# A change to a kernel

A Trainium2 kernel in raw Bass. Each change is traced through the code before it is run; then its result is given, and at the end why.

## The inputs

From the reference program:

~~~python
kernel_name = 'mk_gps_d1_gnn_r32_48c606'
~~~

The reference program's inputs, by name, type and shape:

~~~text
x: float32 [3125, 256]
src: int32 [50000]
dst: int32 [50000]
L0_gnn_W: float32 [256, 256]
L0_gnn_b: float32 [256]
L0_gnn_a_src: float32 [1, 8, 32]
L0_gnn_a_trg: float32 [1, 8, 32]
L0_mix_w_qkv: float32 [768, 256, 5]
L0_mix_bn_gamma: float32 [768]
L0_mix_bn_beta: float32 [768]
L0_mix_w_dw: float32 [768, 1, 5]
L0_mix_w_pw: float32 [768, 32, 1]
L0_mix_w_res: float32 [256, 512, 1]
L0_mix_b_res: float32 [256]
L0_ffn_Wr: float32 [256, 8]
L0_ffn_br: float32 [8]
L0_ffn_W1: float32 [8, 256, 256]
L0_ffn_b1: float32 [8, 256]
L0_ffn_g1: float32 [8, 256]
L0_ffn_be1: float32 [8, 256]
L0_ffn_m1: float32 [8, 256]
L0_ffn_v1: float32 [8, 256]
L0_ffn_W2: float32 [8, 256, 256]
L0_ffn_b2: float32 [8, 256]
L0_ffn_g2: float32 [8, 256]
L0_ffn_be2: float32 [8, 256]
L0_ffn_m2: float32 [8, 256]
L0_ffn_v2: float32 [8, 256]
L0_ffn_Wo: float32 [8, 256, 256]
L0_ffn_bo: float32 [8, 256]
~~~

## The kernel

This version passes the check below. Parts that the changes do not touch are left out, as marked.

~~~python
import math
from contextlib import ExitStack
import numpy as np
import concourse.bass as bass
from concourse import mybir
F32 = mybir.dt.float32
F32R = mybir.dt.float32r
BF16 = mybir.dt.bfloat16
I32 = mybir.dt.int32
I16 = mybir.dt.int16
ALU = mybir.AluOpType
ACT = mybir.ActivationFunctionType
AX = mybir.AxisListType
P = 128
N = 3125
E = 50000
F = 256
KC = F // P
H = 8
DH = F // H
NT = -(-N // P)
LASTN = N - (NT - 1) * P
NPAD = NT * P
HW = F + 2 * H
ROW = F + H
XP = F + 2
C2 = 768
MC = C2 // P
OC = 512
NX = 8
# ... lines 31 to 35 left out
EC = 12
# ... lines 37 to 39 left out
REST, PART = divmod(LASTE, P)
CHUNKS = [EC] * (NG - 1) + [-(-LASTE // P)]
# ... lines 42 to 45 left out
EXPS = ROW
ROWC = 384
XT = 8
MIX0 = 2
# ... lines 50 to 61 stand in the diff
HALVES = [[(t, min(2, FIRST_TILE[b] + BLOCK_TILES[b] - t)) for t in range(FIRST_TILE[b], FIRST_TILE[b] + BLOCK_TILES[b], 2)]
# ... lines 63 to 68 stand in the diff
    return min(BLOCK_TILES[b] * P, left + left % 2)
def cut(start, size):
    return slice(start, start + size) if isinstance(start, int) else bass.ds(start, size)
def need(eng, sem, count):
    if count > 0:
        eng.wait_ge(sem, count)
class Chain:
    def __init__(self, eng, sem):
        self.eng, self.sem, self.n = eng, sem, 0
    def link(self, ins):
        ins.then_inc(self.sem, 1)
        self.n += 1
        self.eng.wait_ge(self.sem, self.n)
def program(nc, a, out):
    with ExitStack() as ctx:
        def sb(name, shape, dt=F32):
            return ctx.enter_context(nc.sbuf_tensor(name, shape, dt))
        def sem(name):
            return ctx.enter_context(nc.semaphore(name))
        table = nc.dram_tensor("projected_rows", [NPAD, ROW], F32, kind="Internal").ap()
        ranges = nc.dram_tensor("group_ranges", [2 * NG], I32, kind="Internal").ap()
        firsts = nc.dram_tensor("group_firsts", [2 * NG], I32, kind="Internal").ap()
        dst16 = nc.dram_tensor("targets16", [NG * EG], I16, kind="Internal").ap()
        bank = [ctx.enter_context(nc.psum_tensor(f"bank{i}", [P, 512], F32)) for i in range(8)]
        b_q, b_k, b_v, b_o, b_z, b_hte = bank[:6]
        b_seg = bank[6:8]
        with ExitStack() as late:
# ... lines 96 to 114 stand in the diff
            early_sb("above_rows", KC * NPAD)
            early_sb("above_sums", (NT + 1) * ROW)
            early_sb("above_slots", 3 * EC * ROW)
            x_all = early_sb("x_in", NT * XP)
        x_in = x_all[:, :].rearrange("p (t f) -> p t f", f=XP)
        FM = sb("feat_rows", [P, KC, NPAD])
        mixed = FM[:, :, :].rearrange("p c (t n) -> p t c n", n=P)
        ACC = sb("sums", [P, NT + 1, ROW])
# ... lines 123 to 127 left out
        U = sb("U", [P, 2, 3, OC])
# ... lines 129 to 135 left out
        ip = sb("ip", [P, MC + 1, P])
        ident = ip[:, 0, :]
        wres = sb("wres", [P, OC // P, F])
# ... lines 139 to 144 left out
        col_i = sb("col_i", [P, 1], I32)
# ... lines 146 to 180 left out
        tiny = sb("tiny", [P, 24])
        epsr = [sb(f"epsr{i}", [P, 2]) for i in range(2)]
# ... lines 183 to 191 stand in the diff
        faff = sb("faff", [P, 4, KC * NX])
        gate = sb("gate", [P, NT, NX])
        winv = sb("winv", [P, NT, H])
        uflat = U[:, :, :, :].rearrange("p a m n -> p (a m n)")
        early = uflat.bitcast(I32)
        dst_rows = early[0:NG, 0:EG]
        dst_l = early[:, EG:EG + NG * EC].rearrange("p (g c) -> p g c", c=EC)
        mod_l = early[:, EG + NG * EC:EG + 2 * NG * EC].rearrange("p (g c) -> p g c", c=EC)
        row_i = early[:, 2432:2432 + P]
# ... lines 201 to 207 stand in the diff
        hbias = ohf[0][:, KC * HW:(KC + 1) * HW]
        wT = ohf[1][:, 0:KC * F].rearrange("p (c n) -> p c n", c=KC)
# ... lines 210 to 212 left out
        S = ohf[1][:, 0:2 * XP].rearrange("p (k n) -> p k n", k=KC)
        kbuf = [U[:, i, 0, :] for i in range(2)]
        vbuf = [U[:, i, 1, :] for i in range(2)]
# ... lines 216 to 223 stand in the diff
        for names_ in (
            "x_pad x_last w_in w_mix w_ffn edge_fill edges idn consts",
# ... lines 226 to 231 left out
            "o_ready o_tr oT_ready r_mm mixed_ready no2_ready",
            "dstb_free win_tmp win_ready hte_ready z_part z_done zl_ready exp_done msg_ready",
# ... lines 234 to 240 stand in the diff
        x_part = [sem(f"x_part{i}") for i in range((NT - 1) // XT)]
# ... lines 242 to 248 stand in the diff
        def rounds_of(t):
            if t == -1:
                return (0,), (1, 2)
            first_ = 3 * (t // 2 + 1)
            both = ((first_,), (first_ + 1,)) if t % 2 == 0 else ((first_ + 2,), ())
            return tuple(tuple(r for r in slot if r < ROUNDS) for slot in both)
        def round_of(r):
            pair, part = divmod(r, 3)
            start = 2 * pair * P
            return pair, range(2 * part, 2 * part + 2), start, min(2 * P, NPAD - start)
        def tiles_of(b):
            return range(FIRST_TILE[b], FIRST_TILE[b] + BLOCK_TILES[b])
# ... lines 261 to 266 left out
        def _(sp):
            sp.wait_ge(s["x_pad"], 1)
# ... lines 269 to 284 left out
            for buf, lay, flat in ((src_l, "src_l", "src"), (dst_l, "dst_l", "dst")):
                sp.dma_start(buf[:, 0:NG - 1, :], a[lay]).then_inc(s["edges"], 16)
                sp.dma_start(buf[:, NG - 1, 0:REST], a[flat + "_t"]).then_inc(s["edges"], 16)
                sp.dma_start(buf[0:PART, NG - 1, REST:REST + 1], a[flat][whole + REST * P:E][:, None]).then_inc(s["edges"], 16)
# ... lines 289 to 293 left out
            ):
                sp.dma_start(dst, src).then_inc(s["w_mix"], 16)
            for dst, src in ((fvec[:, :, :], a["fvec"]), (wr[:, :, :], a["Wr"].rearrange("(k p) e -> p k e", p=P)),
                             (brb[:, :], a["br"][None, :].broadcast_to([P, NX]))):
                sp.dma_start(dst, src).then_inc(s["w_ffn"], 16)
            def targets(g):
                edges = CHUNKS[g] * P
                need(sp, s["dstb_free"], g - 1)
                sp.dma_start(dstb[g % 2][:, 0:edges], dst16[g * EG:g * EG + edges][None, :].broadcast_to([P, edges])).then_inc(dstl[g % 2], 16)
            for t in range(NT):
                sp.wait_ge(s["hp_ready"], t + 1)
                sp.dma_start(table[t * P:(t + 1) * P, :], ACC[:, t, :]).then_inc(s["tout"], 16)
            def weights(e):
# ... lines 307 to 333 stand in the diff
                weights(e)
            full = (NX - 1) * BLOCKS
            for b in range(BLOCKS):
                sp.wait_ge(s["y_add"], full + b + 1)
                for t in tiles_of(b):
                    rows = min(P, N - t * P)
                    sp.dma_start(out[t * P:t * P + rows, :].rearrange("n (c f) -> n c f", c=KC), mixed[0:rows, t]).then_inc(s["out_done"], 16)
            sp.wait_ge(s["out_done"], 16 * NT)
        @block.gpsimd
        def _(pool):
# ... lines 344 to 350 left out
            g.memset(ip[:, 1:MC + 1, :], 0.0).then_inc(s["consts"], 1)
# ... lines 352 to 366 left out
            g.dma_start(first_i, firsts[None, 0:NG].broadcast_to([P, NG])).then_inc(s["rng_in"], 16)
            g.dma_start(firstm_i, firsts[None, NG:2 * NG].broadcast_to([P, NG])).then_inc(s["rng_in"], 16)
            pool.wait_ge(s["d16_out"], 16)
            for i in range(2):
                g.dma_start(dstb[i][:, :], dst16[i * EG:(i + 1) * EG][None, :].broadcast_to([P, EG])).then_inc(dstf[i], 16)
# ... lines 372 to 385 left out
            pool.wait_ge(s["tout"], 16 * NT)
# ... lines 387 to 393 stand in the diff
            chain = Chain(act, s["achain"])
            act.wait_ge(s["rsq_in"], 1)
            A.activation(nd["t0"], nd["t1"], ACT.Sqrt).then_inc(s["rsq_out"], 1)
# ... lines 397 to 399 left out
            A.activation(nd["t1"], nd["t0"], ACT.Ln).then_inc(s["rsq_out"], 1)
            act.preload_act_table_set("natural_log_exp_and_others")
            act.wait_ge(s["wa_mm"], 1)
            A.copy(wx[:, :, F:HW], b_z[:, 0:KC * 2 * H].rearrange("p (k h) -> p k h", k=KC)).then_inc(s["wx_ready"], 1)
            A.copy(hbias[:, F:HW], b_z[:, 64:64 + 2 * H]).then_inc(s["wx_ready"], 1)
            def norm1(t):
                A.activation(x_in[:, t, 0:F], x_in[:, t, 0:F], ACT.Identity, bias=nd["nb"][:, t:t + 1], scale=nd["scale"][:, t:t + 1]).then_inc(s["xs_ready"], 1)
# ... lines 407 to 450 left out
            def batch_norm(r):
                pair, chunks, _, cols = round_of(r)
# ... lines 453 to 457 left out
            def mixed_out(t):
                act.wait_ge(s["r_mm"], t + 1)
                A.copy(mixed[:, t], b_o[:, 0:F].rearrange("p (c n) -> p c n", c=KC)).then_inc(s["mixed_ready"], 1)
            def norms(t):
                act.wait_ge(s["ft_ready"], t + 1)
# ... lines 463 to 468 stand in the diff
                if e < 2:
                    act.wait_ge(s["g_free"], NG - 3)
                else:
                    act.wait_ge(s[ends[m][0]], ends[m][1] * (LAST_STEP[e - 2] + 1))
                A.copy(ew[:, e % 2, 0, m], raw[e % 2][:, m]).then_inc(s["w_hi"], 1)
            def scale_in(tiles):
                chain.link(A.activation(nd["t1"][:, tiles], nd["t0"][:, tiles], ACT.Ln))
                A.activation(nd["rs"][:, tiles], nd["t1"][:, tiles], ACT.Exp, scale=-0.5).then_inc(s["rsq_out"], 1)
# ... lines 477 to 480 left out
            A.activation(tiny[:, 18:24], tiny[:, 12:18], ACT.Exp, scale=-0.5).then_inc(s["rsq_out"], 1)
            act.wait_ge(s["baff_ready"], 1)
            for g in range(NG):
# ... lines 484 to 507 left out
                if g == NT + MIX0 + 1:
                    act.wait_ge(s["faff_in"], 1)
                    chain.link(A.activation(ftmp[:, :, :], fvec[:, 4:10:5, :], ACT.Ln))
                    A.activation(faff[:, 0:4:2, :], ftmp[:, :, :], ACT.Exp, scale=-0.5).then_inc(s["faff_out"], 1)
                    A.copy(wrh[:, :, :], wr[:, :, :]).then_inc(s["wr_hi"], 1)
                    for tt in range(NA, NT):
                        norms(tt)
                    act.wait_ge(s["th_in"], 1)
                    chain.link(A.activation(nd["t1"], nd["t0"], ACT.Ln))
                    A.activation(nd["ff"], nd["t1"], ACT.Exp, scale=-0.5).then_inc(s["rsq_out"], 1)
                if g == NT + MIX0 + 2:
# ... lines 519 to 536 stand in the diff
                act.wait_ge(s["tr2_done"], t + n)
                A.copy(FRH[:, :, t * P:(t + n) * P].rearrange("p k (t n) -> p k t n", n=P),
                       bank[6 + half][:, 0:n * F].rearrange("p (t k n) -> p k t n", k=KC, n=P)).then_inc(s["frh_ready"], n)
            def softmax(b):
                act.wait_ge(s["sm_in"], b + 1)
                tiles = slice(FIRST_TILE[b], FIRST_TILE[b] + BLOCK_TILES[b])
                A.activation(gate[:, tiles, :], gate[:, tiles, :], ACT.Exp).then_inc(s["sm_out"], 1)
            def hidden(n, layer):
                (e, b), par = STEPS[n], n % 2
                cols = columns(b)
                mm, done, hi, lo = (s[f"h{layer + 1}_{x}"] for x in ("mm", "r", "hi", "lo"))
                for m in range(KC):
                    act.wait_ge(mm, n * KC + m + 1)
                    if m == 0:
                        need(act, lo, n)
                    j = e * KC + m
                    A.activation(hid[layer][:, m, 0:cols], bank[2 * layer + m][:, 0:cols], ACT.Relu, bias=faff[:, 2 * layer + 1, j:j + 1],
                                 scale=faff[:, 2 * layer, j:j + 1]).then_inc(done, 1)
                if layer == 0:
                    need(act, s["h2_mm"], (n - 1) * KC)
# ... lines 557 to 575 stand in the diff
                if n + 1 < total:
# ... lines 577 to 595 stand in the diff
            pe.wait_ge(s["wa_ready"], 2)
            for k in range(KC):
                for c in range(KC):
                    T.matmul(b_z[:, k * 2 * H:(k + 1) * 2 * H], wT[:, c, k * P:(k + 1) * P], ablk[:, c, :], start=(c == 0), stop=(c == KC - 1))
            for c in range(KC):
                ins = T.matmul(b_z[:, 64:64 + 2 * H], bcolb[:, c, :], ablk[:, c, :], start=(c == 0), stop=(c == KC - 1))
# ... lines 602 to 632 left out
            def covariance(tiles):
                for t in tiles:
                    pe.wait_ge(s["shifted"], t + 1)
                    rows = P if t < NT - 1 else LASTN
# ... lines 637 to 698 left out
            def channels(r):
                _, chunks, start, cols = round_of(r)
# ... lines 701 to 723 left out
            def mixed_out(t):
                pe.wait_ge(s["oT_ready"], t + 1)
                for c in range(4):
                    half, src = divmod(c, 2)
# ... lines 728 to 764 left out
            def turn2(t, n, half, b):
# ... lines 766 to 769 left out
                for j in range(n):
                    for c in range(KC):
                        ins = T.transpose(bank[6 + half][:, j * F + c * P:j * F + (c + 1) * P], ACC[:, t + j, c * P:(c + 1) * P], ident[:, :])
                ins.then_inc(s["tr2_done"], n)
            def scores(b):
                pe.wait_ge(s["frl_ready"], FIRST_TILE[b] + BLOCK_TILES[b])
                if b == 0:
# ... lines 777 to 787 stand in the diff
                T.matmul(out_, lh, rl, start=False, stop=False)
                return T.matmul(out_, ll, rh, start=False, stop=(k == KC - 1))
            def weights(e, m):
                pe.wait_ge(s["w_hi"], 3 * e + m + 1)
                pe.wait_ge(s["w_lo"], 3 * e + m + 1)
# ... lines 793 to 810 stand in the diff
                if b == 0:
                    weights(e, 1)
                pe.wait_ge(s["h1_hi"], n + 1)
                pe.wait_ge(s["h1_lo"], n + 1)
                need(pe, s["h2_r"], n * KC)
                for m in range(KC):
                    w = slice(m * P, (m + 1) * P)
                    for k in range(KC):
                        ins = split_product(bank[2 + m][:, 0:cols], ew[:, e % 2, 0, 1, k, w], ew[:, e % 2, 1, 1, k, w],
                                            hidh[0][par][:, k, 0:cols], hidl[0][par][:, k, 0:cols], k)
                    ins.then_inc(s["h2_mm"], 1)
            def third(n):
# ... lines 823 to 827 left out
                need(pe, s["y_add"], n)
                for j, nodes_, y in outputs_of(b):
# ... lines 830 to 853 stand in the diff
            turns_of(0)
            first(0)
            scores(0)
            total = NX * BLOCKS
            for n in range(total):
                b, odd = divmod(n, 2)
                if n + 1 < total:
# ... lines 861 to 873 stand in the diff
            V = nc.vector
# ... lines 875 to 891 left out
            for n, part in enumerate(x_part):
                dve.wait_ge(part, 16)
# ... lines 894 to 899 left out
            V.tensor_scalar(nd["t1"], var, LN_EPS, None, ALU.add).then_inc(s["rsq_in"], 1)
# ... lines 901 to 903 left out
            for c in range(KC):
                for q in range(per_chunk):
                    h = c * per_chunk + q
                    rows = slice(q * DH, (q + 1) * DH)
# ... lines 908 to 921 left out
            link(V.tensor_scalar(nd["t1"], nd["t0"], -1.0, 1.0, ALU.mult, ALU.add))
# ... lines 923 to 927 left out
            link(V.tensor_scalar(nd["t1"], nd["t1"], 0.5, None, ALU.mult))
            link(V.tensor_tensor(nd["f0"], nd["t1"], nd["scale"], ALU.mult))
            link(V.tensor_scalar(nd["t2"], nd["n2"], 0.01, None, ALU.min))
            link(V.tensor_scalar(nd["t1"], nd["t2"], 1.0 / 9, 1.0 / 7, ALU.mult, ALU.add))
            for c in (1.0 / 5, 1.0 / 3, 1.0):
                link(V.tensor_tensor(nd["t1"], nd["t1"], nd["t2"], ALU.mult))
                link(V.tensor_scalar(nd["t1"], nd["t1"], c, None, ALU.add))
            link(V.tensor_scalar(nd["t0"], nd["n2"], 0.01, None, ALU.is_lt))
            link(V.tensor_tensor(nd["t1"], nd["t1"], nd["f0"], ALU.subtract))
            link(V.tensor_tensor(nd["t1"], nd["t1"], nd["t0"], ALU.mult))
            link(V.tensor_tensor(nd["f0"], nd["f0"], nd["t1"], ALU.add))
            link(V.reciprocal(nd["inv_f0"], nd["f0"]))
            link(V.tensor_tensor(nd["scale"], nd["rstd"], nd["f0"], ALU.mult))
# ... lines 941 to 970 left out
            V.tensor_reduce(mxr[:, :], b_hte[0:2, 0:P], AX.X, ALU.max).then_inc(s["cm_red"], 1)
            dve.wait_ge(s["k_mm"], 1)
            for t in range(4):
                V.tensor_tensor(x_in[:, t, 0:F], x_in[:, t, 0:F], b_o[:, 0:F], ALU.subtract).then_inc(s["shifted"], 1)
# ... lines 975 to 978 left out
            def shift(tiles):
                for t in tiles:
                    V.tensor_tensor(x_in[:, t, 0:F], x_in[:, t, 0:F], b_o[:, 0:F], ALU.subtract).then_inc(s["shifted"], 1)
# ... lines 982 to 987 stand in the diff
            V.tensor_copy(mod_f[:, :, :], mod_l)
# ... lines 989 to 1072 left out
            def largest_weights(g):
                par = g % 2
                parts = [(P, slice(0, EC))] if CHUNKS[g] == EC else [(P, slice(0, REST)), (PART, slice(REST, REST + 1))]
# ... lines 1076 to 1084 left out
            def accumulate(g, tile):
                for part, mask in ((tile, above), (tile + 1, below)):
                    rows = ACC[:, bass.ds(part, 1), :].rearrange("p a f -> p (a f)")
# ... lines 1088 to 1134 left out
            for q in range(P // 32):
                rows = slice(q * 32, (q + 1) * 32)
# ... lines 1137 to 1167 left out
            V.tensor_tensor(baff[:, 1, :], mixvec[:, 1, :], tiny[:, 12:18], ALU.subtract).then_inc(s["baff_ready"], 1)
            A2 = ATANH_MAX ** 2
            def mix(t):
# ... lines 1171 to 1175 left out
                V.scalar_tensor_tensor(out=qbuf[par].rearrange("p (g d) -> p g d", d=32), in0=b_q[:, :].rearrange("p (g d) -> p g d", d=32),
                                       scalar=0.0, in1=ksum[:, :, None].broadcast_to([P, 16, 32]), op0=ALU.max, op1=ALU.mult).then_inc(s["qk_ready"], 1)
# ... lines 1178 to 1184 left out
                link(V.tensor_tensor(b_v[:, :], vbuf[par], b_v[:, :], ALU.mult))
                V.scalar_tensor_tensor(out=qbuf[par], in0=b_v[:, :], scalar=-1.0, in1=qbuf[par], op0=ALU.mult, op1=ALU.mult).then_inc(s["o_ready"], 1)
# ... lines 1187 to 1196 stand in the diff
            def scale_out(tiles):
                rs, fsq = nd["rs"][:, tiles], nd["fsq"][:, tiles]
                newton(rs, nd["t0"][:, tiles], nd["t1"][:, tiles])
# ... lines 1200 to 1203 left out
                dve.wait_ge(s["mixed_ready"], tiles.stop)
            for g in range(1, NG):
# ... lines 1206 to 1211 left out
                if g == NG - 1:
                    link(largest_weights(g))
                    link(V.tensor_reduce(tiny[:, 0:1], mxe[:, :, :], AX.XY, ALU.max))
                    V.tensor_reduce(mx2[:, 0:1], tiny[:, 0:3], AX.X, ALU.max).then_inc(s["mx_tr"], 1)
                messages(g)
                if g == NG - 1:
# ... lines 1218 to 1226 stand in the diff
                    window(g + 2)
                if 0 <= t < NT:
# ... lines 1229 to 1241 left out
                if g == NT + MIX0 + 1:
# ... lines 1243 to 1258 left out
                    V.tensor_tensor(wrl[:, :, :], wr[:, :, :], wrh[:, :, :].bitcast(F32), ALU.subtract).then_inc(s["wr_lo"], 1)
                if g == NT + MIX0 + 2:
                    dve.wait_ge(s["rsq_out"], 7)
                    newton(nd["ff"], nd["t0"], nd["t1"])
# ... lines 1263 to 1275 stand in the diff
            dve.wait_ge(s["acc_done"], NG)
            dve.drain()
            def weights_of(tiles):
# ... lines 1279 to 1305 stand in the diff
            def rest_rows(t, n, half):
                dve.wait_ge(s["frh_ready"], t + n)
                rows = slice(t * P, (t + n) * P)
                V.tensor_tensor(FRL[:, :, rows].rearrange("p k (t n) -> p k t n", n=P), bank[6 + half][:, 0:n * F].rearrange("p (t k n) -> p k t n", k=KC, n=P),
                                FRH[:, :, rows].bitcast(F32).rearrange("p k (t n) -> p k t n", n=P), ALU.subtract).then_inc(s["frl_ready"], n)
            def softmax_in(b):
# ... lines 1312 to 1318 stand in the diff
                n = BLOCK_TILES[b]
                g_ = gate[:, FIRST_TILE[b]:FIRST_TILE[b] + n, :]
                dve.wait_ge(s["sm_out"], b + 1)
                link(V.tensor_reduce(gred[:, 0:n], g_, AX.X, ALU.add))
                link(V.reciprocal(gred[:, 0:n], gred[:, 0:n]))
                link(V.tensor_tensor(g_, g_, gred[:, 0:n, None].broadcast_to([P, n, NX]), ALU.mult))
                V.sem_inc(s["gates"], 1)
            def rest_of(n, layer):
                cols, par = columns(STEPS[n][1]), n % 2
                dve.wait_ge(s[f"h{layer + 1}_hi"], n + 1)
                V.tensor_tensor(hidl[layer][par][:, :, 0:cols], hid[layer][:, :, 0:cols], hidh[layer][par][:, :, 0:cols].bitcast(F32),
                                ALU.subtract).then_inc(s[f"h{layer + 1}_lo"], 1)
            def add_outputs(n):
                e, b = STEPS[n]
                dve.wait_ge(s["y_mm"], n + 1)
                need(dve, s["y_add"], n)
                for j, nodes_, y in outputs_of(b):
                    t = FIRST_TILE[b] + j
                    rows = nodes_.stop - nodes_.start
                    m = mixed[0:rows, t]
# ... lines 1339 to 1349 stand in the diff
            def rest_rows_of(b):
                for half, (t, n) in enumerate(HALVES[b]):
# ... lines 1352 to 1373 stand in the diff
                if n + 1 < total:
# ... lines 1375 to 1398 stand in the diff
        return np.asarray(i[name])
    def cols(v):
        return v.reshape(NX, KC, P).transpose(2, 0, 1).reshape(P, NX * KC)
# ... lines 1402 to 1434 left out
~~~

## The check

Each version is built for the chip and then run in the instruction-level simulator with its race detector on. The run must end, and the outputs must be finite and agree with the reference within bounds. A version can fail by a data race, a semaphore race, a deadlock, NaN or inf, wrong values, a read of memory that it has not written, or a refusal by the build. The simulator fills memory that was never written with NaN and refuses most reads of bytes that still belong to an earlier tile.

## Change 1, to the kernel above

~~~diff
--- before.py
+++ after.py
@@ -50,12 +50,13 @@
 CUT = 18
 LEAD = 2
 PARTS = 3
-XS = 12
+XS = 4
 BLOCKS = 7
 BLOCK_TILES = [NT // BLOCKS + (i < NT % BLOCKS) for i in range(BLOCKS)]
 FIRST_TILE = [sum(BLOCK_TILES[:b]) for b in range(BLOCKS)]
 STEPS = [(e, i) for i in range(BLOCKS) for e in range(2)] + [(e, i) for e in range(2, NX) for i in range(BLOCKS)]
 RAMP = 2 * BLOCKS
+SHARE = RAMP + 1
 FIRST_STEP = {e: STEPS.index((e, 0)) for e in range(NX)}
 LAST_STEP = {e: STEPS.index((e, BLOCKS - 1)) for e in range(NX)}
 SPLIT = {FIRST_STEP[e] - 2 + m: (e, m) for e in range(2, NX) for m in range(3)}
@@ -63,6 +64,10 @@
           for b in range(BLOCKS)]
 NA = 16
 PAIRS = [(t, min(2, NT - t)) for t in range(0, NT, 2)]
+PIECES = HALVES[0] + list(zip(FIRST_TILE[1:], BLOCK_TILES[1:]))
+STRIP = 32
+STRIPS = P // STRIP
+TURNS = -(-NT // STRIPS)
 MAXB = 512
 def columns(b):
     left = N - FIRST_TILE[b] * P
@@ -96,19 +101,28 @@
             def late_sb(name, columns_, dt=F32R):
                 return late.enter_context(nc.sbuf_tensor(name, [P, columns_], dt))
             late_sb("under_rows", KC * NPAD, F32)
-            late_sb("under_sums", (NT + 1) * ROW, F32)
+            even = [late_sb(f"even{i}", KC * MAXB) for i in range(2)]
+            late_sb("under_rows_8", 8 * ROW - 2 * KC * MAXB, F32)
+            g3_all = late_sb("gates3", NT * STRIP, F32)
+            gT3 = late_sb("gatesT", TURNS * P)
+            bo_split = late_sb("bo_split", F)[:, :]
+            late_sb("under_sums", (NT + 1 - 8) * ROW - NT * STRIP - TURNS * P - F, F32)
             frh_all = late_sb("frh", KC * NPAD)
             frl_all = late_sb("frl", KC * NPAD)
             ew_all = late_sb("ew", 2 * 2 * 3 * KC * F)
             late_sb("under_slots", (SLOTS + 1) * EC * ROW - 2 * KC * NPAD - 2 * 2 * 3 * KC * F, F32)
             hid_all = [late_sb(f"hid{i}", KC * MAXB, F32) for i in range(2)]
-            hil_all = [late_sb(f"hil{i}", KC * MAXB) for i in range(8)]
+            hil_all = [late_sb(f"hil{i}", KC * MAXB) for i in range(4)]
+            late_sb("under_x", 2 * KC * MAXB, F32)
+            odd_ = [late_sb(f"odd{i}", KC * MAXB) for i in range(2)]
         FRH, FRL = (b[:, :].rearrange("p (k n) -> p k n", k=KC) for b in (frh_all, frl_all))
         ew = ew_all[:, :].rearrange("p (i h m k f) -> p i h m k f", i=2, h=2, m=3, k=KC)
         hid = [b[:, :].rearrange("p (k n) -> p k n", k=KC) for b in hid_all]
         hil = [b[:, :].rearrange("p (k n) -> p k n", k=KC) for b in hil_all]
-        hidh = [[hil[4 * layer + par] for par in range(2)] for layer in range(2)]
-        hidl = [[hil[4 * layer + 2 + par] for par in range(2)] for layer in range(2)]
+        second_h, second_l = ([b[i][:, :].rearrange("p (k n) -> p k n", k=KC) for b in (even, odd_)] for i in range(2))
+        hidh = [hil[0:2], second_h]
+        hidl = [hil[2:4], second_l]
+        g3 = g3_all[:, :].rearrange("p (t r) -> p t r", r=STRIP)
         with ExitStack() as early_stack:
             def early_sb(name, columns_, dt=F32):
                 return early_stack.enter_context(nc.sbuf_tensor(name, [P, columns_], dt))
@@ -183,9 +197,11 @@
         lneps = sb("lneps", [P, 1])
         ksum = sb("ksum", [P, 16])
         wr = sb("wr", [P, KC, NX])
-        wrh = sb("wrh", [P, KC, NX], F32R)
-        wrl = sb("wrl", [P, KC, NX], F32R)
+        wr2 = sb("wr2", [P, KC, 2 * NX], F32R)
         brb = sb("brb", [P, NX])
+        low = sb("low", [P, 1])
+        low_i = sb("low_i", [P, 1], I32)
+        keep = sb("keep", [P, 1])
         gred = sb("gred", [P, 4])
         fvec = sb("fvec", [P, 10, KC * NX])
         ftmp = sb("ftmp", [P, 2, KC * NX])
@@ -201,7 +217,7 @@
         first_i = early[:, 2560:2560 + NG]
         firstm_i = early[:, 2560 + NG:2560 + 2 * NG]
         prod = uflat[:, 0:KC * C2].rearrange("p (k n) -> p k n", k=KC)
-        xst = uflat[:, 0:XS * F].rearrange("p (t f) -> p t f", f=F)
+        xst = [uflat[:, i * XS * F:(i + 1) * XS * F].rearrange("p (t f) -> p t f", f=F) for i in range(2)]
         d16 = ohT[1][:, :].bitcast(I16)[0:NG, 0:EG]
         ohf = [oh[i][:, :, :].rearrange("p c w -> p (c w)") for i in range(2)]
         wx = ohf[0][:, 0:KC * HW].rearrange("p (k n) -> p k n", k=KC)
@@ -216,8 +232,8 @@
         qbuf = [U[:, i, 2, :] for i in range(2)]
         nspill = exr[:, :, :].rearrange("p t h -> p (t h)").bitcast(BF16)
         spill = [junk[:, :].bitcast(BF16)[:, i * 512:(i + 1) * 512] for i in range(2)]
-        bo4 = wres[:, :, :].rearrange("p c f -> p (c f)")
-        gT = ip[:, 1:3, :].rearrange("p c n -> p (c n)")
+        wrh, wrl = wr2[:, :, 0:NX], wr2[:, :, NX:2 * NX]
+        bo_raw, bo_hi = wres[:, 0, :], wres[:, 1, :]
         names = ("rstd f0 inv_f0 n2 n t0 t1 t2 fsq no2 rs nf2 ff scale nb").split()
         nd = {k: nodes[:, i, :] for i, k in enumerate(names)}
         s = {}
@@ -234,7 +250,7 @@
             "seg_ready acc_done g_free xoT xhte xoh xseg",
             "ft_ready nf2_ready th_in th_out m_ready faff_in faff_out wr_hi wr_lo",
             "mx_tr mx_red mx_mm winv_ready weighed rstd_in rstd_out xs2_in xs2_ready tr2_done",
-            "frh_ready frl_ready lg_mm sm_in sm_out gates gt_tr gt_ready bo_clear bo_in bo_mm x2b",
+            "frh_ready frl_ready lg_mm sm_in sm_out gates g3_hi g3_in gt_tr gt_ready bo_clear bo_in bo_mm x2b ff_ready scaled rows_added",
             "w_hi w_lo h1_mm h1_r h1_hi h1_lo h2_mm h2_r h2_hi h2_lo y_mm y_add out_done",
         ):
             s.update({k: sem(k) for k in names_.split()})
@@ -242,7 +258,7 @@
         gath = [sem(f"gath{i}") for i in range(SLOTS)]
         dstl = [sem(f"dstl{i}") for i in range(2)]
         dstf = [sem(f"dstf{i}") for i in range(2)]
-        x_back = [sem(f"x_back{i}") for i in range(XS)]
+        x_back = [sem(f"x_back{i}") for i in range(2)]
         w_raw = [sem(f"w_raw{i}") for i in range(2)]
         def exps(par, chunks=EC):
             return b_seg[par][:, EXPS:EXPS + chunks * H].rearrange("p (c h) -> p c h", c=chunks)
@@ -307,27 +323,33 @@
                 for m, w in enumerate(("W1", "W2", "Wo")):
                     src = a[w][e:e + 1].rearrange("e (k p) f -> p (e k) f", p=P)
                     sp.dma_start(raw[e % 2][:, m], src).then_inc(w_raw[e % 2], 16)
+            def rows_back(b):
+                first_ = FIRST_TILE[b]
+                whole_ = min(BLOCK_TILES[b], NT - 1 - first_)
+                src = a["x"][first_ * P:(first_ + whole_) * P, :].rearrange("(t p) f -> p t f", p=P)
+                sp.dma_start(xst[b % 2][:, 0:whole_, :], src).then_inc(x_back[b % 2], 16)
+                if whole_ < BLOCK_TILES[b]:
+                    sp.dma_start(xst[b % 2][0:LASTN, whole_, :], a["x"][(NT - 1) * P:N, :]).then_inc(x_back[b % 2], 16)
             for g in range(2, NG):
                 if g == NT + MIX0 + 4:
                     sp.wait_ge(s["o_tr"], NT)
                     sp.wait_ge(s["no2_ready"], NT)
-                    for t in range(XS):
-                        sp.dma_start(xst[:, t, :], a["x"][t * P:(t + 1) * P, :]).then_inc(x_back[t], 16)
+                    rows_back(0)
+                    rows_back(1)
                 targets(g)
                 if g == NT + MIX0 + 4:
                     sp.wait_ge(s["u_mm"], 3 * NT)
                     sp.wait_ge(s["z_mm"], ROUNDS)
                     weights(0)
                     weights(1)
-            for t in range(XS, NT):
-                sp.wait_ge(s["m_ready"], t - XS + 1)
-                rows = min(P, N - t * P)
-                sp.dma_start(xst[0:rows, t % XS, :], a["x"][t * P:t * P + rows, :]).then_inc(x_back[t % XS], 16)
             sp.wait_ge(s["bo_clear"], 1)
-            for q in range(4):
-                for j in range(4):
-                    row = (q * 4 + j) * NX
-                    sp.dma_start(bo4[row:row + NX, j * F:(j + 1) * F], a["bo"]).then_inc(s["bo_in"], 16)
+            for q in range(STRIPS):
+                for part in range(3):
+                    row = q * STRIP + part * NX
+                    sp.dma_start(bo_raw[row:row + NX, :], a["bo"]).then_inc(s["bo_in"], 16)
+            for b in range(2, BLOCKS):
+                sp.wait_ge(s["rows_added"], b - 1)
+                rows_back(b)
             for e in range(2, NX):
                 sp.wait_ge(s["w_hi"], 3 * (e - 1))
                 sp.wait_ge(s["w_lo"], 3 * (e - 1))
@@ -387,7 +409,7 @@
             for grp in range(NG):
                 gather(grp)
             pool.wait_ge(s["r_mm"], NT)
-            g.memset(bo4, 0.0).then_inc(s["bo_clear"], 1)
+            g.memset(bo_raw, 0.0).then_inc(s["bo_clear"], 1)
         @block.scalar
         def _(act):
             A = nc.scalar
@@ -463,6 +485,8 @@
                 need(act, s["nf2_ready"], t)
                 A.activation(nspill[:, 0:F].rearrange("p (c n) -> p c n", c=KC), mixed[:, t], ACT.Square,
                              accum_out=nd["nf2"][:, t:t + 1]).then_inc(s["nf2_ready"], 1)
+            def scaled(t):
+                A.activation(mixed[:, t], mixed[:, t], ACT.Identity, scale=nd["ff"][:, t:t + 1]).then_inc(s["scaled"], 1)
             def split_weights(e, m):
                 ends = ("h1_mm", KC), ("h2_mm", KC), ("y_mm", 1)
                 act.wait_ge(w_raw[e % 2], 48 * (e // 2 + 1))
@@ -519,18 +543,26 @@
                     act.wait_ge(s["th_in"], 2)
                     A.activation(nd["t1"], nd["n"], ACT.Tanh).then_inc(s["th_out"], 1)
                     act.preload_act_table_set("natural_log_exp_and_others")
+                    act.wait_ge(s["ff_ready"], 1)
+                    for tt in range(FIRST_TILE[2]):
+                        scaled(tt)
+                if g == NT + MIX0 + 3:
+                    for tt in range(FIRST_TILE[2], NT):
+                        scaled(tt)
                 if g == NG - 2:
                     for e in range(2):
                         for m in range(3):
                             split_weights(e, m)
-            def rstd(b):
-                act.wait_ge(s["rstd_in"], b + 1)
-                cols = slice(FIRST_TILE[b], FIRST_TILE[b] + BLOCK_TILES[b])
+            def rstd(i):
+                first_, n = PIECES[i]
+                act.wait_ge(s["rstd_in"], i + 1)
+                cols = slice(first_, first_ + n)
                 chain.link(A.activation(nd["t2"][:, cols], nd["t1"][:, cols], ACT.Ln))
                 A.activation(nd["rstd"][:, cols], nd["t2"][:, cols], ACT.Exp, scale=-0.5).then_inc(s["rstd_out"], 1)
-            def norm2(b):
-                act.wait_ge(s["xs2_in"], b + 1)
-                for t in tiles_of(b):
+            def norm2(i):
+                first_, n = PIECES[i]
+                act.wait_ge(s["xs2_in"], i + 1)
+                for t in range(first_, first_ + n):
                     A.activation(ACC[:, t, 0:F].rearrange("p (c n) -> p c n", c=KC), mixed[:, t], ACT.Identity,
                                  bias=nd["nb"][:, t:t + 1], scale=nd["rstd"][:, t:t + 1]).then_inc(s["xs2_ready"], 1)
             def features2(t, n, half):
@@ -557,19 +589,20 @@
                 else:
                     need(act, s["y_mm"], n - 1)
                 act.wait_ge(done, n * KC + KC)
-                if n < 2 and layer == 1:
-                    act.wait_ge(s["m_ready"], NT)
                 A.copy(hidh[layer][par][:, :, 0:cols], hid[layer][:, :, 0:cols]).then_inc(hi, 1)
             def features_of(b):
                 for half, (t, n) in enumerate(HALVES[b]):
                     features2(t, n, half)
             rstd(0)
             norm2(0)
-            features_of(0)
             rstd(1)
+            features2(*HALVES[0][0], 0)
+            norm2(1)
+            features2(*HALVES[0][1], 1)
             hidden(0, 0)
-            norm2(1)
-            softmax(0)
+            rstd(2)
+            norm2(2)
+            features_of(1)
             total = NX * BLOCKS
             for n in range(total):
                 b, odd = divmod(n, 2)
@@ -577,19 +610,28 @@
                     hidden(n + 1, 0)
                 if n in SPLIT:
                     split_weights(*SPLIT[n])
+                if n == 0:
+                    softmax(0)
+                if not odd and 0 < b < BLOCKS - 1:
+                    features_of(b + 1)
                 if odd and b + 2 < BLOCKS:
-                    rstd(b + 2)
+                    rstd(b + 3)
                 if odd and b + 1 < BLOCKS:
                     softmax(b + 1)
                 hidden(n, 1)
-                if not odd and b + 1 < BLOCKS:
-                    features_of(b + 1)
                 if odd and b + 2 < BLOCKS:
-                    norm2(b + 2)
-                if n == RAMP:
+                    norm2(b + 3)
+                if n == SHARE - 2:
+                    act.wait_ge(s["gates"], BLOCKS)
+                    A.copy(g3[:, :, 0:NX].bitcast(F32R), gate[:, :, :])
+                    A.copy(g3[:, :, 2 * NX:3 * NX].bitcast(F32R), gate[:, :, :])
+                    act.wait_ge(s["bo_in"], 16 * 3 * STRIPS)
+                    A.copy(bo_hi.bitcast(F32R), bo_raw).then_inc(s["g3_hi"], 1)
+                if n == SHARE:
                     act.wait_ge(s["gt_tr"], 1)
-                    A.copy(gT[:, 0:P], bank[6][:, 0:P])
-                    A.copy(gT[0:NT * NX - P, P:2 * P], bank[6][0:NT * NX - P, P:2 * P]).then_inc(s["gt_ready"], 1)
+                    A.copy(gT3[:, 0:4 * P], bank[6][:, 0:4 * P])
+                    A.copy(gT3[:, 4 * P:6 * P], bank[7][:, 0:2 * P])
+                    A.copy(gT3[0:STRIP, 6 * P:7 * P], bank[7][0:STRIP, 2 * P:3 * P]).then_inc(s["gt_ready"], 1)
         @block.tensor
         def _(pe):
             T = nc.tensor
@@ -777,11 +819,11 @@
                     pe.wait_ge(s["wr_lo"], 1)
                 for j, t in enumerate(tiles_of(b)):
                     rows = slice(t * P, (t + 1) * P)
-                    o = bank[7][:, j * NX:(j + 1) * NX]
+                    o = bank[7][:, j * 2 * NX:(j + 1) * 2 * NX]
                     for k in range(KC):
-                        T.matmul(o, FRH[:, k, rows], wrh[:, k, :], start=(k == 0), stop=False)
-                        T.matmul(o, FRH[:, k, rows], wrl[:, k, :], start=False, stop=False)
-                        ins = T.matmul(o, FRL[:, k, rows], wrh[:, k, :], start=False, stop=(k == KC - 1))
+                        T.matmul(o, FRH[:, k, rows], wr2[:, k, :], start=(k == 0), stop=False)
+                    for k in range(KC):
+                        ins = T.matmul(o[:, 0:NX], FRL[:, k, rows], wrh[:, k, :], start=False, stop=(k == KC - 1))
                 ins.then_inc(s["lg_mm"], 1)
             def split_product(out_, lh, ll, rh, rl, k):
                 T.matmul(out_, lh, rh, start=(k == 0), stop=False)
@@ -793,18 +835,22 @@
             def first(n):
                 e, b = STEPS[n]
                 cols, par = columns(b), e % 2
+                start = FIRST_TILE[b] * P
                 if b == 0:
                     weights(e, 0)
-                if e == 0:
-                    pe.wait_ge(s["frl_ready"], FIRST_TILE[b] + BLOCK_TILES[b])
-                nodes_ = slice(FIRST_TILE[b] * P, FIRST_TILE[b] * P + cols)
+                parts = [(t * P, (t + c) * P) for t, c in HALVES[0]] if n == 0 else [(0, cols)]
                 need(pe, s["h1_r"], n * KC)
-                for m in range(KC):
-                    w = slice(m * P, (m + 1) * P)
-                    for k in range(KC):
-                        ins = split_product(bank[m][:, 0:cols], ew[:, par, 0, 0, k, w], ew[:, par, 1, 0, k, w],
-                                            FRH[:, k, nodes_], FRL[:, k, nodes_], k)
-                    ins.then_inc(s["h1_mm"], 1)
+                for lo, hi in parts:
+                    if e == 0:
+                        pe.wait_ge(s["frl_ready"], -(-(start + hi) // P))
+                    nodes_ = slice(start + lo, start + hi)
+                    for m in range(KC):
+                        w = slice(m * P, (m + 1) * P)
+                        for k in range(KC):
+                            ins = split_product(bank[m][:, lo:hi], ew[:, par, 0, 0, k, w], ew[:, par, 1, 0, k, w],
+                                                FRH[:, k, nodes_], FRL[:, k, nodes_], k)
+                        if hi == cols:
+                            ins.then_inc(s["h1_mm"], 1)
             def second(n):
                 (e, b), par = STEPS[n], n % 2
                 cols = columns(b)
@@ -830,24 +876,24 @@
                     for k in range(KC):
                         ins = split_product(y, hidh[1][par][:, k, nodes_], hidl[1][par][:, k, nodes_], ew[:, e % 2, 0, 2, k, :], ew[:, e % 2, 1, 2, k, :], k)
                 ins.then_inc(s["y_mm"], 1)
+            def gates_turned():
+                flat = g3_all[:, :]
+                pe.wait_ge(s["g3_in"], 1)
+                for i in range(TURNS):
+                    rows = min(P, NT * STRIP - i * P)
+                    ins = T.transpose(bank[6 + i // 4][0:rows, i % 4 * P:(i % 4 + 1) * P], flat[:, i * P:i * P + rows], ident[:, :])
+                ins.then_inc(s["gt_tr"], 1)
             def shares(i):
-                flat = gate[:, :, :].rearrange("p t e -> p (t e)")
-                if i == 0:
-                    pe.wait_ge(s["gates"], BLOCKS)
-                    T.transpose(bank[6][:, 0:P], flat[:, 0:P], ident[:, :])
-                    T.transpose(bank[6][0:NT * NX - P, P:2 * P], flat[:, P:NT * NX], ident[:, :]).then_inc(s["gt_tr"], 1)
-                    return
                 if i == 1:
                     pe.wait_ge(s["gt_ready"], 1)
-                    pe.wait_ge(s["bo_in"], 256)
                 for n in range(2 * i - 2, min(2 * i, len(PAIRS))):
                     t, tiles = PAIRS[n]
-                    row = t * NX % P // 32 * 32
-                    rows = min(32, NT * NX - t // 4 * 32)
                     need(pe, s["x2b"], n - 1)
-                    c = t % 4 * F
-                    T.matmul(bank[6 + n % 2][:, 0:tiles * F], gT[row:row + rows, t * NX // P * P:(t * NX // P + 1) * P],
-                             bo4[row:row + rows, c:c + tiles * F], start=True, stop=True).then_inc(s["bo_mm"], 1)
+                    for j in range(tiles):
+                        i_, row = (t + j) // STRIPS, (t + j) % STRIPS * STRIP
+                        ins = T.matmul(bank[6 + n % 2][:, j * F:(j + 1) * F], gT3[row:row + STRIP, i_ * P:(i_ + 1) * P],
+                                       bo_split[row:row + STRIP, :], start=True, stop=True)
+                    ins.then_inc(s["bo_mm"], 1)
             def turns_of(b):
                 for half, (t, n) in enumerate(HALVES[b]):
                     turn2(t, n, half, b)
@@ -861,13 +907,15 @@
                     first(n + 1)
                 if odd and b + 1 < BLOCKS:
                     scores(b + 1)
-                second(n)
                 if not odd and b + 1 < BLOCKS:
                     turns_of(b + 1)
+                second(n)
                 if n >= 1:
                     third(n - 1)
-                if RAMP <= n < RAMP + 8:
-                    shares(n - RAMP)
+                if n == SHARE:
+                    gates_turned()
+                if SHARE < n < SHARE + 8:
+                    shares(n - SHARE)
             third(total - 1)
         @block.vector
         def _(dve):
@@ -982,6 +1030,9 @@
             shift(range(4, CUT))
             V.tensor_copy(dk[:, :, 1], b_o[:, F:F + KC])
             V.tensor_copy(col_f[:, :], col_i[:, :])
+            link(V.tensor_scalar(low_i[:, :], col_i[:, :], 3 * NX, None, ALU.bitwise_and))
+            link(V.tensor_scalar(low[:, :], low_i[:, :], 2 * NX, None, ALU.is_equal))
+            V.tensor_scalar(keep[:, :], low[:, :], -2.0, 1.0, ALU.mult, ALU.add)
             V.tensor_copy(row_f, row_i)
             V.tensor_copy(dst_f[:, :, :], dst_l)
             link(V.tensor_scalar(mod_l, dst_l, P - 1, None, ALU.bitwise_and))
@@ -1187,10 +1238,13 @@
             def with_bias(t):
                 V.scalar_tensor_tensor(out=mixed[:, t], in0=mixed[:, t], scalar=nd["rs"][:, t:t + 1], in1=bres[:, :].rearrange("p (c n) -> p c n", c=KC),
                                        op0=ALU.mult, op1=ALU.add).then_inc(s["ft_ready"], 1)
-            def with_rows(t):
-                dve.wait_ge(x_back[t % XS], 16 * (t // XS + 1))
-                V.scalar_tensor_tensor(out=mixed[:, t], in0=mixed[:, t], scalar=nd["ff"][:, t:t + 1],
-                                       in1=xst[:, t % XS, :].rearrange("p (c n) -> p c n", c=KC), op0=ALU.mult, op1=ALU.add).then_inc(s["m_ready"], 1)
+            def add_rows(b):
+                n = BLOCK_TILES[b]
+                partial = FIRST_TILE[b] + n == NT
+                m = mixed[:, FIRST_TILE[b]:FIRST_TILE[b] + n]
+                dve.wait_ge(s["scaled"], FIRST_TILE[b] + n)
+                dve.wait_ge(x_back[b % 2], 16 * (b // 2 + 1 + partial))
+                V.tensor_tensor(m, m, xst[b % 2][:, 0:n, :].rearrange("p t (c n) -> p t c n", c=KC), ALU.add).then_inc(s["rows_added"], 1)
             def scale_in(tiles):
                 dve.wait_ge(s["no2_ready"], tiles.stop)
                 V.tensor_scalar(nd["t0"][:, tiles], nd["no2"][:, tiles], MIN_NORM ** 2, None, ALU.max).then_inc(s["rsq_in"], 1)
@@ -1218,9 +1272,6 @@
                     dve.wait_ge(s["mx_mm"], 1)
                     V.tensor_reduce(mxr[0:1, :], b_hte[0:1, 0:P], AX.X, ALU.max).then_inc(s["mx_red"], 1)
                 collect(g - 1)
-                if g == NT + MIX0 + 3:
-                    for tt in range(6, 12):
-                        with_rows(tt)
                 if g + 1 < NG:
                     scores(g + 1)
                 if g + 2 < NG:
@@ -1263,13 +1314,14 @@
                     V.tensor_tensor(nd["n"], nd["t0"], nd["ff"], ALU.mult).then_inc(s["th_in"], 1)
                     dve.wait_ge(s["th_out"], 1)
                     link(V.tensor_scalar(nd["t1"], nd["t1"], MAXNORM, None, ALU.min))
-                    link(V.tensor_tensor(nd["ff"], nd["ff"], nd["t1"], ALU.mult))
-                    for tt in range(6):
-                        with_rows(tt)
+                    V.tensor_tensor(nd["ff"], nd["ff"], nd["t1"], ALU.mult).then_inc(s["ff_ready"], 1)
+                if g == NT + MIX0 + 3:
+                    add_rows(0)
             def split_weights(e, m):
                 dve.wait_ge(s["w_hi"], 3 * e + m + 1)
                 V.tensor_tensor(ew[:, e % 2, 1, m], raw[e % 2][:, m], ew[:, e % 2, 0, m].bitcast(F32), ALU.subtract).then_inc(s["w_lo"], 1)
             split_weights(0, 0)
+            add_rows(1)
             dve.wait_ge(s["mx_mm"], 2)
             link(V.tensor_scalar(guard[:, :], b_hte[:, 256:257], GAT_EPS, 1e-37, ALU.mult, ALU.max))
             collect(NG - 1)
@@ -1279,27 +1331,30 @@
                 link(V.tensor_scalar(winv[:, tiles, :], ACC[:, tiles, F:ROW], guard[:, 0:1], None, ALU.add))
                 V.reciprocal(winv[:, tiles, :], winv[:, tiles, :]).then_inc(s["winv_ready"], 1)
             weights_of(slice(0, BLOCK_TILES[0]))
-            def node_rows(b):
-                first_, n = FIRST_TILE[b], BLOCK_TILES[b]
+            def node_rows(i):
+                first_, n = PIECES[i]
                 ts = slice(first_, first_ + n)
+                b = max(i - 1, 0)
                 dve.wait_ge(s["winv_ready"], min(b, 1) + 1)
                 y = ACC[:, ts, 0:F].rearrange("p t (h d) -> p t h d", h=H)
                 link(V.tensor_tensor(y, y, winv[:, ts, :][:, :, :, None].broadcast_to([P, n, H, DH]), ALU.mult))
                 m = mixed[:, ts]
+                dve.wait_ge(s["rows_added"], b + 1)
                 link(V.tensor_tensor(m, m, ACC[:, ts, 0:F].rearrange("p t (c n) -> p t c n", c=KC), ALU.add))
-            def statistics(b):
-                ts = tiles_of(b)
-                cols = slice(ts[0], ts[-1] + 1)
-                for t in ts:
+            def statistics(i):
+                first_, n = PIECES[i]
+                cols = slice(first_, first_ + n)
+                for t in range(first_, first_ + n):
                     ins = V.bn_stats(stats[:, t, :], mixed[:, t])
                 link(ins)
-                for t in ts:
+                for t in range(first_, first_ + n):
                     ins = V.bn_aggr(mv[:, t, :], stats[:, t, :])
                 link(ins)
                 V.tensor_scalar(nd["t1"][:, cols], mv[:, cols, 1], LN_EPS, None, ALU.add).then_inc(s["rstd_in"], 1)
-            def rstd(b):
-                cols = slice(FIRST_TILE[b], FIRST_TILE[b] + BLOCK_TILES[b])
-                dve.wait_ge(s["rstd_out"], b + 1)
+            def rstd(i):
+                first_, n = PIECES[i]
+                cols = slice(first_, first_ + n)
+                dve.wait_ge(s["rstd_out"], i + 1)
                 newton(nd["rstd"][:, cols], nd["t1"][:, cols], nd["t2"][:, cols])
                 V.scalar_tensor_tensor(out=nd["nb"][:, cols], in0=mv[:, cols, 0], scalar=-1.0, in1=nd["rstd"][:, cols],
                                        op0=ALU.mult, op1=ALU.mult).then_inc(s["xs2_in"], 1)
@@ -1312,7 +1367,8 @@
                 n = BLOCK_TILES[b]
                 g_ = gate[:, FIRST_TILE[b]:FIRST_TILE[b] + n, :]
                 dve.wait_ge(s["lg_mm"], b + 1)
-                link(V.tensor_tensor(g_, bank[7][:, 0:n * NX].rearrange("p (t e) -> p t e", e=NX), brb[:, None, :].broadcast_to([P, n, NX]), ALU.add))
+                link(V.tensor_reduce(g_, bank[7][:, 0:n * 2 * NX].rearrange("p (t h e) -> p t e h", h=2, e=NX), AX.X, ALU.add))
+                link(V.tensor_tensor(g_, g_, brb[:, None, :].broadcast_to([P, n, NX]), ALU.add))
                 link(V.tensor_reduce(gred[:, 0:n], g_, AX.X, ALU.max))
                 V.tensor_tensor(g_, g_, gred[:, 0:n, None].broadcast_to([P, n, NX]), ALU.subtract).then_inc(s["sm_in"], 1)
             def softmax_out(b):
@@ -1339,11 +1395,17 @@
                     ins = V.scalar_tensor_tensor(out=m, in0=y.rearrange("p (c n) -> p c n", c=KC), scalar=gate[0:rows, t, e:e + 1], in1=m,
                                                  op0=ALU.mult, op1=ALU.add)
                 ins.then_inc(s["y_add"], 1)
+            def split_gates():
+                dve.wait_ge(s["g3_hi"], 1)
+                V.memset(g3[:, :, 3 * NX:STRIP], 0.0)
+                V.tensor_tensor(g3[:, :, NX:2 * NX], gate[:, :, :], g3[:, :, 0:NX], ALU.subtract)
+                link(V.tensor_scalar(bo_hi, bo_hi, keep[:, 0:1], None, ALU.mult))
+                V.scalar_tensor_tensor(out=bo_split, in0=bo_raw, scalar=low[:, 0:1], in1=bo_hi, op0=ALU.mult, op1=ALU.add).then_inc(s["g3_in"], 1)
             def add_shares(i):
                 for n in range(2 * i - 2, min(2 * i, len(PAIRS))):
                     t, tiles = PAIRS[n]
                     dve.wait_ge(s["bo_mm"], n + 1)
-                    dve.wait_ge(s["y_add"], RAMP + i)
+                    dve.wait_ge(s["y_add"], SHARE + i)
                     m = mixed[:, t:t + tiles]
                     V.tensor_tensor(m, m, bank[6 + n % 2][:, 0:tiles * F].rearrange("p (t c n) -> p t c n", t=tiles, c=KC), ALU.add).then_inc(s["x2b"], 1)
                     dve.wait_ge(s["x2b"], n + 1)
@@ -1352,22 +1414,22 @@
                     rest_rows(t, n, half)
             node_rows(0)
             statistics(0)
+            node_rows(1)
+            rstd(0)
+            statistics(1)
             split_weights(0, 1)
-            rstd(0)
+            rstd(1)
+            rest_rows(*HALVES[0][0], 0)
             weights_of(slice(BLOCK_TILES[0], NT))
+            rest_rows(*HALVES[0][1], 1)
+            split_weights(1, 0)
+            node_rows(2)
+            statistics(2)
+            rest_of(0, 0)
+            rstd(2)
+            softmax_in(0)
             split_weights(0, 2)
-            node_rows(1)
-            statistics(1)
-            rest_rows_of(0)
-            rstd(1)
-            for m in range(3):
-                split_weights(1, m)
-            for tt in range(12, 19):
-                with_rows(tt)
-            rest_of(0, 0)
-            softmax_in(0)
-            for tt in range(19, NT):
-                with_rows(tt)
+            rest_rows_of(1)
             total = NX * BLOCKS
             for n in range(total):
                 b, odd = divmod(n, 2)
@@ -1375,24 +1437,29 @@
                     rest_of(n + 1, 0)
                 if n == 0:
                     softmax_out(0)
+                if n < 2:
+                    split_weights(1, n + 1)
                 if n in SPLIT:
                     split_weights(*SPLIT[n])
+                if not odd and 0 < b < BLOCKS - 1:
+                    rest_rows_of(b + 1)
                 if odd and b + 2 < BLOCKS:
-                    rstd(b + 2)
+                    rstd(b + 3)
                 if odd and b + 1 < BLOCKS:
                     softmax_in(b + 1)
                 rest_of(n, 1)
-                if not odd and b + 1 < BLOCKS:
-                    rest_rows_of(b + 1)
                 if odd and b + 1 < BLOCKS:
                     softmax_out(b + 1)
                 if n >= 1:
                     add_outputs(n - 1)
                 if not odd and b + 2 < BLOCKS:
-                    node_rows(b + 2)
-                    statistics(b + 2)
-                if RAMP < n < RAMP + 8:
-                    add_shares(n - RAMP)
+                    add_rows(b + 2)
+                    node_rows(b + 3)
+                    statistics(b + 3)
+                if n == SHARE - 1:
+                    split_gates()
+                if SHARE < n < SHARE + 8:
+                    add_shares(n - SHARE)
             add_outputs(total - 1)
 def _layout(i):
     def g(name):
~~~

### Trace

1. Hunks in order.
 - Constants: XS 12→4, SHARE = 15, PIECES, STRIP 32, STRIPS 4, TURNS 7.
 - Late layout: `even`, `gates3`, `gatesT`, `bo_split` over ACC; `under_x` and `odd_` replace hil 4..7.
 - Small tensors: `wr2`, `low`, `low_i`, `keep`. `xst` becomes two buffers in U, and `bo_raw`/`bo_hi` lie in `wres`.
 - Semaphores: g3_hi, g3_in, ff_ready, scaled and rows_added added; x_back 12→2.
 - SP: `rows_back`, 12 bias loads. Pool: memset of `bo_raw`.
 - ACT: `scaled`, pieces for rstd/norm2, reordered loop, m_ready wait gone, g3 and gT3 copies.
 - PE: router product 16 wide, `first` in parts, turns before `second`, `gates_turned`, one matmul per tile in `shares`.
 - DVE: masks, `add_rows`, pieces, reordered start and loop, `split_gates`, shares one step later.

2. Numbers. NT = 25, LASTN = 53, BLOCK_TILES = 4,4,4,4,3,3,3, FIRST_TILE = 0,4,8,12,16,19,22. PIECES = (0,2),(2,2),(4,4),(8,4),(12,4),(16,3),(19,3),(22,3). The largest index used is b+3 = 7 at b = 4, which exists. NG = 33.

3. Late layout over ACC (26*264 = 6864 words): 2048+64+800+896+256+2800 = 6864, so frh and later keep their places. even0 is words 0..1023 (tiles 0..3), even1 1024..2047 (tiles 3..7), g3 2112..2911 (tiles 8..11), gatesT up to 3807, bo_split up to 4063 (tile 15).

4. Does `hidden(0,1)` overwrite rows not yet turned? It waits h2_mm. PE issues `turns_of(1)` before `second(0)`, and the Trainium skill's TensorE page says matmuls complete in program order. So tiles 0..7 are read before even0 or even1 is written. `weights_of(4..24)`, which reads ACC sums, precedes `rest_of(0, 0)` on DVE, and `second(0)` waits h1_lo 1. Ordered.

5. Removed m_ready waits. The old wait guarded hil 4..6 against xst in U. xst is now the first 2048 words of U, and `under_x` reserves 2048 words at the old hil4 place. The declaration between ACC and U is left out; the old layer-0 code without that wait is consistent with U beginning at hil4. Then odd0/odd1 miss xst.

6. Row loads. Block 0 gives x_back[0] 16, block 2 gives 32, block 4 gives 48, block 6 (two DMAs) 80. `16 * (b // 2 + 1 + partial)` at b=6 is 16*5 = 80. Odd: 16, 32, 48. `rows_back(b)` waits rows_added b-1, so block b-2 has been consumed. The tail rows 53..127 of block 6's last tile hold block 4's old rows, which are written and finite.

7. Can `add_rows(0)` at DVE g=30 hang? It needs scaled 8 from ACT g=29, which follows ff_ready from DVE g=29. It also needs SP's load ahead of targets(31); the old code waited on that load already at DVE g=29. `add_rows(1)` needs scaled 8. `add_rows(2)` needs 12, given at ACT g=30. No cycle.

8. Startup. DVE: node_rows(0), statistics(0), node_rows(1), rstd(0) (rstd_out 1), statistics(1) gives rstd_in 2. ACT: rstd(0), norm2(0), rstd(1), features2 tile 0, norm2(1). DVE rstd(1) gives xs2_in 2 before waiting frh_ready 2. PE turns (2,2), then `first(0)`. ACT hidden(0,0) then rstd(2), with rstd_in 3 posted before DVE's rest_of(0,0). All progress.

9. w_lo order is now (0,0),(0,1),(1,0),(0,2). Counts no longer name the piece. PE `weights(1, 0)` waits 4, so (0,2) is included; that split follows softmax_in(0), whose lg_mm comes from scores(0), before first(1). third(0) comes after first(1), so its wait for 3 is safe. SP waits w_lo 3 for `weights(2)` into raw[0] while (0,2) may be unread? `rows_back(6)` waited rows_added 5, posted at DVE n=4, so it is read. Closed by that line.

10. Loop, n=0: PE first(1), turns_of(1), second(0); ACT features_of(1) sits before the loop and needs tr2_done 6 and 8; PE reaches them after h1_r 2 and w_lo 4. DVE rest_rows_of(1) is last before the loop, with softmax_in(0) earlier. n=1: scores(1) waits frl_ready 8, given; rstd(3) uses statistics(3) from n=0. n=2: ACT hidden(3,0), features_of(2), hidden(2,1) matches PE first(3), turns_of(2), second(2). n=10: turns_of(6) needs piece 7, normalised at n=9. The bank waits inside `turn2` are left out.

11. `first(0)` in halves: banks 0 and 1, columns 0:256 then 256:512. The second start clears bits of the finished half only; data stay. h1_mm increments at hi = 512 alone. frl_ready waits are 2 and 4. For the last block ceil(3126/128) = 25.

12. Router: columns j*16..j*16+15, k=0 with start, k=1 adds, FRL adds on the first 8. The reduce over h sums both halves. Columns 8..15 end without their own stop, but the skill gives last_mm no effect on hardware. The reduce has one PSUM input. Bank 7 holds 64 columns.

13. Shares. ACT n=13 waits gates 7 (DVE n=11) and bo_in 192 = 12*16. g3 columns: 0..7 high, 16..23 high, 8..15 rest, 24..31 zero; every word is written. `low` is 1 where p & 24 = 16, keep -1 there: bo_split rows are high, high, raw-high, and zeros from the memset. The product is the three-term split. low_i is a bitwise result in int32 and links precede its readers.

14. gates_turned at PE n=15 after g3_in (DVE n=14): seven transposes, the last with 32 rows. gT3 copies cover 4*128, 2*128 and 32 rows of the seventh. Tile 24 reads block 6, row 0, covered. shares(1) at n=16 waits gt_ready; pair 12 comes at i=7. add_shares(i) waits y_add 15+i, exactly what add_outputs(n-1) has posted.

15. Within a pair of two tiles, two 32-row matmuls at rows 0 and 32, or 64 and 96, write the same bank back to back, in different columns. The PSUM page says different row tiles must not write one bank at once, and gives an error or wrong sums on silicon. The old code had one matmul per pair and alternated banks. Nothing waits between these two. Whether the simulator's detector models this within the PE queue is not shown; both are on one in-order engine and touch disjoint columns. It remains the main open risk.

16. wr2 equals wrh+wrl in size; low, low_i and keep add 12 bytes of data. Semaphores fall by five. scaled is a legal in-place Identity with a per-partition scale.

17. Weighing: no cycle, stale read or wrong count was found. The riskiest new accesses are the even buffers over ACC, closed by `turns_of(b + 1)` ahead of `second(n)`, and the early w_lo count, closed by rows_added. The row-tile pair of step 15 is the leading way to fail, as a PSUM conflict. The forecast is a pass.

Verdict before the run: it passes the check (chance of passing: 80 in 100).

### Result

The version failed with a data race.

~~~text
PsumBankConflict: PSUM bank conflict (core 0): PE WRITE(bank6) and the earlier PE WRITE(bank6) both use PSUM bank 6, partitions 0-31, and nothing orders them: the earlier instruction is PE instruction #2422 and engine PE is only synchronized with PE instructions through #2373. PSUM collision: two Tensor Engine matmuls from different row tiles (stationary operands at SBUF partitions 0 and 32, tiling mode 32x128) write the same PSUM bank quadrant (partitions 0-127 and 0-127) without ordering. The PE array runs different row tiles of one tiling mode concurrently; on trn2 this is NRT error 1004 (PSUM_COLLISION) at 4 or more fp32 columns per matmul and silently wrong sums at 1-2 columns.
Prior Instruction I-9140 :  PE Matmult wait:S[gt_ready]>=1 out=[dt.float32@bank6_set:[[512, 128], [1, 256]]] in=[dt.float32r@bo_split_set:[[256, 32], [1, 256]], dt.float32r@gatesT_set:[[896, 32], [1, 128]]] start_tensor_calc=True stop_tensor_calc=True tile_size=(32, 128) tile_position=(0, 0) 
Current Instruction I-9141 :  PE Matmult out=[dt.float32@bank6_set+256:[[512, 128], [1, 256]]] in=[dt.float32r@bo_split_set+8192:[[256, 32], [1, 256]], dt.float32r@gatesT_set+28672:[[896, 32], [1, 128]]] start_tensor_calc=True stop_tensor_calc=True tile_size=(32, 128) tile_position=(32, 0)  update:S[bo_mm]++1
~~~

## Trying a fix

Step 15 names it: I-9140 (`bo_split`, row tile 0) and I-9141 (row tile 32) are pair 0's two matmuls in `shares(1)`, both into bank6. `bo_mm` rises only after the second. The repair counts `bo_mm` per tile and makes PE wait; no other printed matmul contracts 32-row slices.

~~~diff
--- before.py
+++ after.py
@@ -892,7 +892,7 @@
                     for j in range(tiles):
                         i_, row = (t + j) // STRIPS, (t + j) % STRIPS * STRIP
-                        ins = T.matmul(bank[6 + n % 2][:, j * F:(j + 1) * F], gT3[row:row + STRIP, i_ * P:(i_ + 1) * P],
-                                       bo_split[row:row + STRIP, :], start=True, stop=True)
-                    ins.then_inc(s["bo_mm"], 1)
+                        need(pe, s["bo_mm"], t + j)
+                        T.matmul(bank[6 + n % 2][:, j * F:(j + 1) * F], gT3[row:row + STRIP, i_ * P:(i_ + 1) * P],
+                                 bo_split[row:row + STRIP, :], start=True, stop=True).then_inc(s["bo_mm"], 1)
             def turns_of(b):
                 for half, (t, n) in enumerate(HALVES[b]):
@@ -1405,5 +1405,5 @@
                 for n in range(2 * i - 2, min(2 * i, len(PAIRS))):
                     t, tiles = PAIRS[n]
-                    dve.wait_ge(s["bo_mm"], n + 1)
+                    dve.wait_ge(s["bo_mm"], t + tiles)
                     dve.wait_ge(s["y_add"], SHARE + i)
                     m = mixed[:, t:t + tiles]
~~~

Each tile's matmul now starts after the preceding one has completed, so two row tiles never meet in a bank. `bo_mm` runs to 25; DVE waits for 2, 4, and finally 25, matching `t + tiles`. Every later increment follows PE's wait on the earlier ones, so no count races, and PE waits only on work it has issued. The remaining risk is a later fault, in the shares or output sums, that this stop hid. Chance of passing: 87 in 100.

The patched version passed the check.

The pass confirms that the pair's two matmuls are now apart, with every later check passed; the patched version was not run on a chip. The patch cures the collision but orders more than needed: the wait also stands at `j = 0`, where the matmul just before wrote the other bank. A wait at `j = 1` alone would likely suffice; it was not run.

## Why change 1 failed

The deciding rule is on the Trainium skill's PSUM page: two TensorE writes from different row tiles must not be in one bank and quadrant at once. Disjoint columns do not help.

Before the change each pair was one matmul, so neighbouring matmuls alternated banks, and the `x2b` wait kept a bank from reuse until DVE had added its last contents. That wait now stands once per pair, before both writes.

A chip would meet the fault: at 256 fp32 columns per matmul, the page gives error 1004 (not run).

The trace in hindsight. Step 15 found the exact pair and rule and kept them as the main open risk, but set against them that "both are on one in-order engine and touch disjoint columns". Both facts hold, but they do not keep the writes apart. The TensorE page says row tiles run concurrently, starting about 4 ns apart.

The printed code was enough to expect the fault on the first `shares(1)`: rows 0 and 32, one bank, no wait between. Step 15 also compared the old code by its single matmul per pair and alternating banks, but did not name its other protection, the `x2b` wait before a bank is reused. Step 17 then called the fault a way to fail and still forecast a pass at 80.

Step 7 has a small slip: `add_rows(0)` waits for `scaled` 4 (`FIRST_TILE[0] + 4`), not 8. Its finding of no cycle stands, since ACT posts 8 at g=29.

To carry over. When matmuls of one tiling mode whose stationary operands lie in different row tiles write the same PSUM bank and quadrant, check that a wait on the earlier one's completion orders them; neither disjoint columns nor the PE queue's order is enough.
